# A change to a kernel

A Trainium2 kernel in raw Bass. Each change is traced through the code before it is run; then its result is given, and at the end why.

## The inputs

The reference program's inputs, by name, type and shape:

~~~text
x: float32 [2, 512, 128]
cond_1024: float32 [2, 128]
itok_BxSx2_0_63: int32 [2, 512, 2]
mask_BxS_bk0: bool [2, 512]
L0_cond_W_ada: float32 [128, 768]
L0_cond_b_ada: float32 [768]
L0_cond_Wq: float32 [128, 128]
L0_cond_bq: float32 [128]
L0_cond_Wk: float32 [128, 128]
L0_cond_bk: float32 [128]
L0_cond_Wv: float32 [128, 128]
L0_cond_bv: float32 [128]
L0_cond_Wo: float32 [128, 128]
L0_cond_bo: float32 [128]
L0_cond_W1: float32 [128, 512]
L0_cond_b1: float32 [512]
L0_cond_W2: float32 [512, 128]
L0_cond_b2: float32 [128]
L1_cond_qkv_w: float32 [128, 384]
L1_cond_qkv_b: float32 [384]
L1_cond_proj_w: float32 [128, 128]
L1_cond_proj_b: float32 [128]
L1_cond_fc1_w: float32 [128, 512]
L1_cond_fc1_b: float32 [512]
L1_cond_fc2_w: float32 [512, 128]
L1_cond_fc2_b: float32 [128]
L1_cond_ada_w: float32 [128, 768]
L1_cond_ada_b: float32 [768]
L2_cond_w_scale: float32 [128, 128]
L2_cond_w_offset: float32 [128, 128]
L2_cond_wq: float32 [128, 128]
L2_cond_wk: float32 [128, 128]
L2_cond_wv: float32 [128, 128]
L2_cond_wo: float32 [128, 128]
L2_cond_mlp_ln_scale: float32 [128]
L2_cond_w1: float32 [128, 512]
L2_cond_w2: float32 [512, 128]
L3_cond_ada_w: float32 [128, 384]
L3_cond_ada_b: float32 [384]
L3_cond_ssm_w1: float32 [128, 128]
L3_cond_ssm_b1: float32 [128]
L3_cond_ssm_w2: float32 [128, 128]
L3_cond_ssm_b2: float32 [128]
L3_cond_bwd_w1: float32 [128, 128]
L3_cond_bwd_b1: float32 [128]
L3_cond_bwd_w2: float32 [128, 128]
L3_cond_bwd_b2: float32 [128]
L3_cond_ffada_w: float32 [128, 384]
L3_cond_ffada_b: float32 [384]
L3_cond_ff_w1: float32 [128, 256]
L3_cond_ff_b1: float32 [256]
L3_cond_ff_w2: float32 [256, 128]
L3_cond_ff_b2: float32 [128]
~~~

## The kernel

This version passes the check below. Parts that the changes do not touch are left out, as marked.

~~~python
from contextlib import ExitStack
import numpy as np
import concourse.bass as bass
from concourse import mybir
F32 = mybir.dt.float32
BF16 = mybir.dt.bfloat16
I32 = mybir.dt.int32
U8 = mybir.dt.uint8
ALU = mybir.AluOpType
ACT = mybir.ActivationFunctionType
AX_X = mybir.AxisListType.X
P = 128
NB, S, D, H, HD, FF = 2, 512, 128, 16, 8, 512
T = S // P
LAYERS = 3
CHAINS = LAYERS * NB
LAST = CHAINS + NB - 1
SCORE_SCALE = [HD ** -0.5, HD ** -0.5, D ** -0.5]
EPS = [1e-5, 1e-6, 1e-5, 1e-6]
PARTS_Q = [0, 0, 0, 1, 1, 2]
PARTS_K = [0, 1, 2, 0, 1, 0]
STACK_K = 16 * len(PARTS_K)
HALVES = 2
PAIRS = H // HALVES
SPREAD = 8
MAX_COL, ZERO_COL = 6, 7
MAX_SLOTS = slice(SPREAD * 6 + MAX_COL, SPREAD * 9 + MAX_COL + 1, SPREAD)
ZERO_SLOTS = slice(SPREAD * 6 + ZERO_COL, SPREAD * 9 + ZERO_COL + 1, SPREAD)
MAX_BANKS = 3
EXP_BANKS = 4
RING_P = 16
MOD = 14
V_BIAS, V_ONE, V_BQ, V_BK, V_BV, V_B1, V_LN2, V_SSM1, V_FF1, V_TQ, V_TK, V_ZERO, V_N = 0, 14, [28, 31, 49], [29, 32, 49], [30, 33, 49], [34, 38, None], 42, 43, 45, [None, 47, 49], [None, 48, 49], 49, 50
W_Q, W_K, W_V, W_O, W_1, W_2, W_TQ, W_TK = 0, 128, 256, 384, 512, 1024, 1536, 1664
CLOCK_PRODUCTS = {"WO": 8, "W2": 6, "W2S": 6}
FIRST_PRODUCTS = [16, 2, 4]
EARLY_GATES = 1
WARM_BEATS = 4
HALF = S // 2
TH = T // 2
WHOLE = 2
QUARTERS = (3, 4)
GROUPS = H // 4
HALF_BEATS = PAIRS * TH
GROUP_BEATS = HALF_BEATS // GROUPS
QUADS = HALF_BEATS // 2
def cols_of(h):
    return slice(tiles_of(h)[0] * P, (tiles_of(h)[-1] + 1) * P)
def tiles_of(h):
    return range(T) if h == WHOLE else range(h - 1, h) if h in QUARTERS else range(h * TH, (h + 1) * TH)
def half_of(h):
    return 1 if h in QUARTERS else h
def pieces_of(k):
    return (0,) + QUARTERS if k == LAST else (0, 1)
def halves_of(h):
    return (0, 1) if h == WHOLE else (h,)
def chain_of_job_layers(k):
    return k // NB, k % NB
CHUNKS = {"W1": 4, "W1S": 2, "W1F": 2}
def max_pair_of(m):
    return 2 * (m // GROUP_BEATS) + (m % GROUP_BEATS) // TH, m % TH
def exp_pair_of(n):
    return 2 * (n // GROUP_BEATS) + n % 2, (n % GROUP_BEATS) // 2
JOBS = dict(zip("abcdefghijklq", [(k, h) for k in range(NB, CHAINS + NB) for h in pieces_of(k)]))
def with_counts(names, k, h):
    return [(name, k, h, names[:n].count(name)) for n, name in enumerate(names)]
def job_items(k, h):
    if k < NB:
        return with_counts(["ST", "XH", "TR", "K", "Q"], k, h)
    def mlp(w):
        return [w] * CHUNKS[w] + ["W2" + w[2:]]
    names = ["OT", "WO", "SX", "XH", "TR"] + mlp("W1") + ["SX", "XH", "TR"]
    if k < CHAINS:
        names += ["K", "Q", "RK", "RQ", "SQ"]
    else:
        names += ["MK"] + mlp("W1S") + ["SX", "XH", "TR"] + mlp("W1F")
    return with_counts(names, k, h)
def gelu_of(name, layer):
    return "GELU" if name == "W1S" or (name == "W1" and layer == 1) else "TANH"
def copies(k):
    return with_counts(["DK"] * 3 + ["DQ"] * 3, k, WHOLE)
def streams():
    half_jobs = range(2 * CHAINS)
    tiles = [("MAX", hc, m) for hc in half_jobs for m in range(HALF_BEATS)]
    table = {
        "E": [("EXP", hc, n, j) for hc in half_jobs for n in range(HALF_BEATS) for j in range(HALVES)],
        "m": [tile + (0,) for tile in tiles], "n": [tile + (1,) for tile in tiles],
        "S": [("SPLIT", G, 0, 0) for G in range(2 * CHAINS * GROUPS)], "R": [("ROWS", G, 0, 0) for G in range(2 * CHAINS * GROUPS)],
        "P": [("PV", i, 0, 0) for i in range(2 * CHAINS * QUADS)], "O": [("OUT", hc, 0, 0) for hc in half_jobs],
        "G": [("OG", hc, WHOLE, 0) for hc in half_jobs], "F": [("FOLD", k, WHOLE, 0) for k in range(NB, CHAINS + NB)],
        "V": [("V", k, WHOLE, 0) for k in range(1, CHAINS)], "Z": [("ZQ", k, WHOLE, 0) for k in range(NB, CHAINS)],
        "D": [item for k in range(1, CHAINS) for item in copies(k)],
        "t": with_counts(["ST", "XH", "TR", "K", "Q", "SQ"], 1, WHOLE), "w": [("WARM", n, 0, 0) for n in range(WARM_BEATS)],
        "A": [("ANG", b, WHOLE, 0) for b in range(NB)], "r": [("RED", n, WHOLE, 0) for n in range(2 * NB)], "s": [("SIN", 0, WHOLE, 0)],
        "x": [("XG0", 0, WHOLE, 0)], "y": [("GATE", 0, WHOLE, c) for c in range(EARLY_GATES, 3)],
    }
    return table | {letter: job_items(*job) for letter, job in JOBS.items()}
ORDER_TEXT = """
mnmnnmmnmSnmnRmntwnmyAwSmEEnErEwnmtwnREEmytEEEnmPEmEnntSmmEEnRVEmDnEntEmnEmEDSPnmEEnEPRmmSEDEEnAnmtPRnDEmEnEPEmEmnEEmESPnEDmEnER
DPnEErmnxPOEEmnEESPmEmEnRPmEEnGEEEmPESFEEnmnrPRmEanEEnEmESaEEPRanEmnEEPEmEmEEnPamEnEmEPnOErnEEaSGEmPRmnbamnabaabmbnEEabanEmEnbZb
ambbSmnSabbsmnRbPPEnmnaaabEmaEnmEbESnmERPRmEEEnnbbbEEEmEnPDmmEnaEEPEnbEmEEDmSPEnEEmnRPDnOEmEDEEGmESPEnDcnDEEmRFccVnEmEPEcmnmESEc
PnnEmRccnmccnmESEcmnEEEmRPEnEEmnPEEEcmnEPmEncEEPSEnmnEEPmOEmcGRSEEnmcdEncddREEnmdEFmPPnEndmEcSddmncddnmEEdEZEdnmEEPmdEEnRPnEdcEm
nESEmddddREDnEmEdmESPDEnEmEnPRDmEnEDEmPEnEEDmnEEnPOESEDmEnmVGEmEnRSPenEmFEmPRnEmEEnPEmEnEEeEmEnSPmEnEmERPnEmEEEPenEEmePnEEmEnPOm
SEnEeGmERPEEnmfeeZnmfefSenmfeEnmEfRPennmfffefnEmEfefEEmnSEfneeePRmEefmEnEEnPmESEnffffREmEEemnESPmEEnmEPDRnnEEEmEPnEmEnEPmDODEfDD
EDnEEGSmEPEngmmEEEnRPSEEmnnEVgEmEEgEnPRmngEEPmnEEmEPESEmEnmEPRnEmEgnEEmPSEEnnEmPORnmgGggmnhgEmSEnhhggmEEEnEPgmEEnRPhgmnEmhggEnEE
nmhhnmhggShnEmESZhEhnmhERgPRnEEmPhEmEnEmhhnEhhEDDhESmEnEmPRnDEnEmEDPnmEEnEDDSPmEEnEmRPOEnmEEEGEnPimSEEEinmEEEPiRmEnEEnEPEmEEmEni
SPEmEnmEPRiEnEEmnPEmnEEEnPSmEnEmEPORmniGimniimEEnSiiRnEmEmEEVjnmEEnEiPEmEnEnEPESmnEiEmRiPmnjiSiFnEmEEnRPmnPEmEmEnjSEPEmEEEnPREmE
nEmPjnmOEEnEPmESEEGnEmEPREnkjmEnEmEPnEEESPREEkEkEPEEEEiEiEPkEEEFjPiPOkjjjGjqlkkjllqqlkjqkklqjlkqllklqqqjqqljljkqklijqlqkklllqjql
jlqkjqiijjlkqkiqljqqklqlkklk
"""
def make_order():
    first = with_counts(["ST", "XH", "TR", "K", "Q", "DK", "DK", "DK", "DQ", "DQ", "DQ", "V"], 0, WHOLE)
    first[5:5] = [("SQ", 0, h, 0) for h in range(2)]
    order = first[:2] + [("ADA0", 0, WHOLE, 0)] + first[2:]
    order += [("ADA1", 0, WHOLE, 0)] + [("GATE", 0, WHOLE, c) for c in range(EARLY_GATES)] + [("POS", 0, WHOLE, 0)]
    of = {letter: iter(stream) for letter, stream in streams().items()}
    order += [next(of[letter]) for letter in "".join(ORDER_TEXT.split())]
    assert all(next(stream, None) is None for stream in of.values())
    return order
EXP_ITEMS = ("EXP", "ROWS", "TR", "K", "Q", "V", "OT", "ANG", "W1", "W1S", "W1F")
MAX_ITEMS = ("MAX", "ADA0", "ADA1", "GATE", "OG", "WO", "RK", "RQ", "W2", "W2S", "W2F")
def shared(norm):
    return norm[1] in (0, 1) and norm[0] >= NB
def next_gated(k, c):
    layer = k // NB
    return {(1, 0): ("W2", k), (1, 1): ("WO", k + NB), (2, 0): ("W2", k), (3, 1): ("W2S", k), (3, 2): ("W2F", k)}.get((layer, c))
def exp_tile(hc, n, j):
    return 32 * hc + HALVES * n + j
ORDER = make_order()
def number_uses():
    exp_use, max_use, filled, e, m = {}, {}, [], 0, 0
    for item in ORDER:
        if item[0] in EXP_ITEMS:
            exp_use[item] = e
            e += 1
        elif item[0] in MAX_ITEMS:
            max_use[item] = m
            filled.append((m,))
            m += 1
    return exp_use, max_use, filled
EXP_USE, MAX_USE, FILLED = number_uses()
FULL = {n: f + 1 for f, banks in enumerate(FILLED) for n in banks}
def previous_in_bank():
    before, latest = {}, {}
    for banks in FILLED:
        for n in banks:
            before[n] = latest.get(n % MAX_BANKS)
            latest[n % MAX_BANKS] = n
    return before
BEFORE = previous_in_bank()
def number_items(*names):
    numbers = {}
    for item in ORDER:
        if item[0] in names:
            numbers[item] = len(numbers)
    return numbers
NORM_NO = {item[1:]: n for item, n in number_items("ST", "SX").items()}
SCALED = {}
for _item in number_items("XH"):
    SCALED[_item[1:]] = max(SCALED.values(), default=0) + (1 if shared(_item[1:]) else len(tiles_of(_item[2])))
SHARED_NO = {norm: n for n, norm in enumerate(norm for norm in SCALED if shared(norm))}
COS_NO = {item: n for n, item in enumerate(i for i in number_items("K", "Q") if i[1] >= NB)}
ROPED_NO = number_items("RK", "RQ")
SPLIT_K_NO = {item[1:3]: n for n, item in enumerate(i for i in number_items("K", "RK") if i[0] == "RK" or i[1] < NB)}
SPLIT_Q_NO = {item[1:3]: n for n, item in enumerate(i for i in number_items("SQ") if i[1] > 0)}
FOLD_NO = {item[1]: n for item, n in number_items("FOLD").items()}
MASK_NO = {item[1:3]: n for item, n in number_items("MK").items()}
def norms_by_half():
    seen, slot, earlier = [[[] for t in range(T)] for _ in range(2)], {}, {}
    for k, h, c in NORM_NO:
        own = seen[k == LAST]
        slot[k, h, c] = 2 * (k == LAST) + len(own[tiles_of(h)[0]]) % 2
        earlier[k, h, c] = sorted({own[t][-2] for t in tiles_of(h) if len(own[t]) > 1})
        for t in tiles_of(h):
            own[t].append((k, h, c))
    return slot, earlier
SLOT, TWO_BEFORE = norms_by_half()
# ... lines 178 to 192 left out
GATED_NO = number_gated()
def check_plan():
    at, n = {}, 0
    for item in ORDER:
        n += 1
        at[item] = n
    def two_later(norm):
        return [key for key in NORM_NO if norm in TWO_BEFORE[key]]
# ... lines 201 to 226 left out
GATE_OF = {("WO", 1): (0, 0), ("W2", 1): (0, 1), ("WO", 2): (1, 0), ("W2", 2): (1, 1), ("W2S", 3): (2, 0), ("W2F", 3): (2, 1)}
def build(nc, ins, y):
    ctx = ExitStack()
    with ctx:
        def sb(name, shape, dt=F32):
            return ctx.enter_context(nc.sbuf_tensor(name, shape, dt))
        def sem(name):
            return ctx.enter_context(nc.semaphore(name))
# ... lines 235 to 237 left out
        k_stack = sb("k_stack", [P, NB, PAIRS, S], BF16)
# ... lines 239 to 276 left out
        half = sb("half", [P, 5])
        mx = sb("mx", [P, 2, TH, 4])
        mparts = sb("mparts", [P, 2, TH, 4, 2], BF16)
        ones_rows = sb("ones_rows", [4, S], BF16)
        mrows = sb("mrows", [8, 2, HALF], BF16)
        ang, turns = hid_12[:, 0:2], hid_12[:, 2]
        def xhat(slot, t):
            return xhat_12[:, slot, t, :] if slot < 2 else work[:, slot - 2, t * P:(t + 1) * P]
        def hT(slot):
            return hT_12[:, slot, :] if slot < 2 else work[:, slot, :]
        def hid(k, c):
            return hid_12[:, c, :] if k < LAST else rot1[:, c // 2, c % 2, :]
        pflat = probs[:, :, :].rearrange("p a b -> p (a b)")
        first_ada, rows, cwide = pflat[:, 0:2 * D], w[1][:, 0:13 * D], xg[:, 0]
        def ada(col):
            if col < 2:
                return first_ada[:, col * D:(col + 1) * D]
            return w[2][:, (col - 2) * D:(col - 1) * D] if col < 16 else w[3][:, (col - 16) * D:(col - 15) * D]
        max_ps = ctx.enter_context(nc.psum_tensor("max_ps", [P, MAX_BANKS, S], F32))
        exp_ps = ctx.enter_context(nc.psum_tensor("exp_ps", [P, EXP_BANKS, S], F32))
        pv_ps = ctx.enter_context(nc.psum_tensor("pv_ps", [P, S], F32))
        x_in = [sem(f"x{b}_in") for b in range(NB)]
        small_in, ada0_in, ada1_in, rows_in = sem("small_in"), sem("ada0_in"), sem("ada1_in"), sem("rows_in")
        w_in = [sem(f"w{n}_in") for n in range(LAYERS + 1)]
        late_in, pos_in = sem("late_in"), sem("pos_in")
        k_zero = [sem(f"k_zero{b}") for b in range(NB)]
        q_zero = [sem(f"q_zero{b}") for b in range(NB)]
        v_set = [sem(f"v_set{b}") for b in range(NB)]
        zeros_set, ones_tile_set, first_tile_set = sem("zeros_set"), sem("ones_tile_set"), sem("first_tile_set")
        ones_set = [sem(f"ones_set{b}") for b in range(NB)]
        stacked_k = [sem(f"stacked_k{b}") for b in range(NB)]
        stacked_q = [sem(f"stacked_q{b}") for b in range(NB)]
        max_full, max_read = sem("max_full"), sem("max_read")
        exp_full, exp_read = sem("exp_full"), sem("exp_read")
        max_split = sem("max_split")
        rows_in_stack = [sem(f"rows_in_stack{n}") for n in range(2)]
        quad_done, quad_out = sem("quad_done"), sem("quad_out")
        cond_ready, silu_exp, mod_ready = sem("cond_ready"), sem("silu_exp"), sem("mod_ready")
        gate_b_ready, folded = sem("gate_b_ready"), sem("folded")
        id_ready, pos_ready, ang_ready, sincos = sem("id_ready"), sem("pos_ready"), sem("ang_ready"), sem("sincos")
        stats_ready, rstd_ready, xhat_ready, xhat_pool, h_masked, mask_set = sem("stats_ready"), sem("rstd_ready"), sem("xhat_ready"), sem("xhat_pool"), sem("h_masked"), sem("mask_set")
        cos_done, roped, split_k, split_q = sem("cos_done"), sem("roped"), sem("split_k"), sem("split_q")
        first_split = [sem(f"first_split{h}") for h in range(2)]
        first_q, first_half_read = sem("first_q"), sem("first_half_read")
        xg_ready, y_out = sem("xg_ready"), sem("y_out")
        dve_step, pool_step = sem("dve_step"), sem("pool_step")
        def max_bank(n):
            return max_ps[:, n % MAX_BANKS, :]
        def exp_bank(n):
            return exp_ps[:, n % EXP_BANKS, :]
        def read_by_act(use):
            return exp_read, EXP_USE[use] + 1
        def read_by_dve(use):
            return max_read, FULL[MAX_USE[use]]
        def mlp_weights(name, layer, b):
            if name in ("W1", "W2"):
                t = w[layer - 1]
                return t[:, W_1:W_1 + FF], t[:, W_2:W_2 + FF] if (name, layer) not in GATE_OF else wg[:, b, D:D + FF]
            t = w[LAYERS]
            return (t[:, 0:256], wg[:, b, D:D + 256]) if name in ("W1S", "W2S") else (t[:, 512:768], wg[:, b, D + 256:D + 512])
        def norm_of(name, k):
            layer = k // NB
            if layer == 0 or name == "W1":
                return 0
            return 2 if name == "W1F" else 1
        def h_of(name, k, h):
            return hT(SLOT[k, h if k < NB or h != WHOLE else 0, norm_of(name, k)])
        def h_ready(name, k, h):
            c = norm_of(name, k)
            return exp_read, max(EXP_USE["TR", k, hh, c] + 1 for hh in ((WHOLE,) if k < NB else halves_of(h)))
        def set_ones(engine, b):
            cols = v_ones[:, b].rearrange("p t (a c j) e -> p (t a) c j e", c=2, j=4)
            for c in range(2):
                ins = engine.memset(cols[:, :, c, :, 16 * c + HD:16 * c + HD + 1], 1.0)
            ins.then_inc(v_set[b], 1)
        LATE = 16 * 5
        W_IN = [48, 32, 32, 32]
        def q_rows_copied(k):
            return 16 * len(PARTS_Q) * (k // NB + 1) + 16 * (k // NB)
        block = ctx.enter_context(nc.Block())
        @block.sync
        def _(sp):
# ... lines 359 to 361 left out
            for j in range(HALVES):
                sp.dma_start(vec_qk[64 * j:64 * j + 64, :], ins["vec"][j::HALVES]).then_inc(small_in, 16)
            sp.dma_start(x[:, 1], ins["x"][1].rearrange("(t p) d -> p t d", p=P)).then_inc(x_in[1], 16)
            sp.dma_start(w[2][:, 0:14 * D], ins["ada"][:, 2 * D:16 * D]).then_inc(ada1_in, 16)
            sp.dma_start(w[3][:, 0:4 * D], ins["ada"][:, 16 * D:20 * D]).then_inc(ada1_in, 16)
            sp.dma_start(rows, ins["rows"].to_broadcast([P, 13 * D])).then_inc(rows_in, 16)
            def stack(k, which, part, target, of_part, split_done, split_no, done):
                b = k % NB
                sp.wait_ge(split_done, 3 * split_no[k, WHOLE if k < NB else 1] + part + 1)
                for r in range(len(of_part)):
                    if of_part[r] == part:
                        sp.dma_start(target[r::SPREAD, b], parts[:, which, part, :]).then_inc(done[b], 16)
            def load_weights(n, cols):
                sp.dma_start(w[n][:, cols], ins[f"w{n}"][:, cols]).then_inc(w_in[n], 16)
            def background(G):
# ... lines 377 to 384 left out
                elif G == 1:
                    for j in range(HALVES):
                        sp.dma_start(rot2[64 * j:64 * j + 64], ins["rot2"][j::HALVES]).then_inc(late_in, 16)
                elif G < 4 + 2 * LAYERS:
                    if G == 4:
                        sp.wait_ge(*read_by_dve(("ADA1", 0, WHOLE, 0)))
                        sp.wait_ge(gate_b_ready, 1)
                    n = 1 + (G - 4) // 2
                    width = w[n].shape[1] // 2
                    load_weights(n, slice(width * (G % 2), width * (G % 2) + width))
            for item in ORDER:
                name, k, h, c = item
                if name == "ROWS":
                    G = k
                    hc, g = G // GROUPS, G % GROUPS
                    b = (hc // 2) % NB
                    sp.wait_ge(*read_by_act(item))
                    sp.dma_start(q_stack[MAX_SLOTS, b, 2 * g:2 * g + 2, cols_of(hc % 2)], mrows[:, G % 2, :]).then_inc(rows_in_stack[G % 2], 16)
                    background(G)
                if name == "ZQ":
                    sp.wait_ge(*read_by_act(("EXP", 2 * (k - NB) + 1, HALF_BEATS - 1, 1)))
                    sp.dma_start(q_stack[MAX_SLOTS, k % NB], k_stack[ZERO_SLOTS, k % NB]).then_inc(stacked_q[k % NB], 16)
                if name == "DK":
                    if k < NB and c == 0:
                        sp.wait_ge(k_zero[k], 1)
                        sp.wait_ge(ones_tile_set, 1)
                        sp.dma_start(k_stack[MAX_SLOTS, k], ones_rows[:, :].unsqueeze(1).to_broadcast([4, PAIRS, S])).then_inc(ones_set[k], 16)
                    stack(k, 0, c, k_stack, PARTS_K, split_k, SPLIT_K_NO, stacked_k)
                if name == "DQ":
                    if c == 0 and k == 1:
                        sp.wait_ge(q_zero[k], 1)
                    if k > 0:
                        stack(k, 1, c, q_stack, PARTS_Q, split_q, SPLIT_Q_NO, stacked_q)
                if name == "POS":
                    sp.dma_start(freq[:, :], ins["freq"]).then_inc(pos_in, 16)
                    sp.dma_start(pos_i[:, :, :], ins["pos"]).then_inc(pos_in, 16)
                    sp.wait_ge(q_zero[0], 1)
                    for r in range(len(PARTS_Q)):
                        sp.wait_ge(first_split[1], PARTS_Q[r] + 1)
                        sp.dma_start(q_stack[r::SPREAD, 0, :, HALF:S], parts[:, 1, PARTS_Q[r], HALF:S]).then_inc(stacked_q[0], 16)
                if name == "W2F":
                    b = k % NB
                    sp.wait_ge(*read_by_dve((name, k, h, 0)))
                    sp.dma_start(y[b, cols_of(h)].rearrange("(t p) d -> p t d", p=P), x[:, b, tiles_of(h)[0]:tiles_of(h)[-1] + 1]).then_inc(y_out, 16)
            sp.wait_ge(y_out, 16 * sum(len(pieces_of(CHAINS + b)) for b in range(NB)))
        @block.tensor
        def _(pe):
            def take_max(n):
                if BEFORE[n] is not None:
                    pe.wait_ge(max_read, FULL[BEFORE[n]])
            def take_exp(n):
                if n >= EXP_BANKS:
                    pe.wait_ge(exp_read, n - EXP_BANKS + 1)
            def product_by_half(out, weights, rhs):
                for j in range(HALVES):
                    mm = pe.matmul(out[64 * j:64 * j + 64, :], weights[:, j::HALVES], rhs, start=True, stop=True)
                return mm
            def half(stack, b, pair, j):
                return stack[64 * j:64 * j + 64, b, pair, :]
            def keep_clock_up(products):
                for _ in range(products):
                    pe.matmul(pv_ps[:, :], k_stack[:, 0, 0, 0:P], q_stack[:, 0, 0, :], start=True, stop=True)
            def first_products(n):
                for _ in range(n):
                    pe.matmul(pv_ps[:, :], warm[:, 0:P], warm[:, :], start=True, stop=True)
            def token_product(out, lhs, tiles, weights):
                for n, t in enumerate(tiles):
                    mm = pe.matmul(out[:, n * D:(n + 1) * D], lhs[:, t * P:(t + 1) * P], weights, start=True, stop=True)
                return mm
            def score_for_max(hc, m, j):
                n = MAX_USE["MAX", hc, m, j]
                pair, t = max_pair_of(m)
                t += TH * (hc % 2)
                b = (hc // 2) % NB
                take_max(n)
                return pe.matmul(max_bank(n), half(q_stack, b, pair, j)[:, t * P:(t + 1) * P], half(k_stack, b, pair, j), start=True, stop=True)
            def score_for_exp(hc, n, j, of_two):
                e = EXP_USE["EXP", hc, n, j]
                pair, k_tiles = exp_pair_of(n)
                b, kt = (hc // 2) % NB, TH * k_tiles + of_two
                if of_two == 0:
                    take_exp(e)
                return pe.matmul(exp_bank(e)[:, of_two * HALF:(of_two + 1) * HALF], half(k_stack, b, pair, j)[:, kt * P:(kt + 1) * P],
                                 half(q_stack, b, pair, j)[:, cols_of(hc % 2)], start=True, stop=True)
            def dense(item):
                name, k, h, c = item
                layer, b = chain_of_job_layers(k)
                cols, tiles = cols_of(h), tiles_of(h)
                if name == "ADA0":
                    n = MAX_USE[item]
# ... lines 475 to 477 left out
                    for m, col in enumerate((0, 1)):
                        mm = pe.matmul(max_bank(n)[:, 2 * m:2 * m + 2], ada(col), cond[:, :], start=True, stop=True)
                    mm.then_inc(max_full, 1)
                    first_products(FIRST_PRODUCTS[1])
# ... lines 482 to 514 left out
                elif name in ("K", "Q"):
# ... lines 516 to 519 left out
                    take_exp(n)
                    product_by_half(exp_bank(n)[:, 0:len(tiles) * P], w[layer][:, o:o + D], h_of(name, k, h)[:, cols]).then_inc(exp_full, 1)
                elif name == "V":
                    n = EXP_USE[item]
                    pe.wait_ge(*h_ready(name, k, h))
                    take_exp(n)
                    token_product(exp_bank(n), h_of(name, k, h), tiles, w[layer][:, W_V:W_V + D]).then_inc(exp_full, 1)
                elif name in ("RK", "RQ"):
                    n = MAX_USE[item]
# ... lines 529 to 531 left out
                    take_max(n)
                    product_by_half(max_bank(n)[:, 0:HALF], w[layer][:, o:o + D], h_of(name, k, h)[:, cols]).then_inc(max_full, 1)
                elif name == "ANG":
                    n = EXP_USE[item]
                    pe.wait_ge(pos_ready, 1)
                    take_exp(n)
                    product_by_half(exp_bank(n), freq[:, :], pos_f[:, k, :]).then_inc(exp_full, 1)
                elif name == "OG":
                    n = MAX_USE[item]
                    pe.wait_ge(quad_out, k + 1)
                    take_max(n)
                    for t in range(TH):
# ... lines 544 to 547 left out
                elif name == "OT":
                    n = EXP_USE[item]
                    pe.wait_ge(*read_by_dve(("OG", 2 * (k - NB) + half_of(h), WHOLE, 0)))
                    take_exp(n)
                    for tt, t in enumerate(tiles):
                        mm = pe.transpose(exp_bank(n)[:, tt * P:(tt + 1) * P], o_tok[:, half_of(h), t % TH, :], ident[:, :])
                    mm.then_inc(exp_full, 1)
                elif name == "WO":
                    n = MAX_USE[item]
                    pe.wait_ge(*read_by_act(("OT", k, h, 0)))
                    if (name, layer) in GATE_OF:
                        pe.wait_ge(folded, FOLD_NO[k] + 1)
# ... lines 560 to 562 left out
                    if (k, h) == (LAST, QUARTERS[-1]):
                        pe.wait_ge(quad_out, 2 * CHAINS)
                        keep_clock_up(CLOCK_PRODUCTS[name])
                elif name in CHUNKS:
# ... lines 567 to 574 left out
                        pe.wait_ge(w_in[LAYERS], W_IN[LAYERS])
                    w1, _ = mlp_weights(name, layer, b)
                    take_exp(n)
                    pe.matmul(exp_bank(n)[:, 0:len(tiles) * P], w1[:, c * P:(c + 1) * P], h_of(name, k, h)[:, cols], start=True, stop=True).then_inc(exp_full, 1)
                elif name[:2] == "W2":
                    n = MAX_USE[item]
                    chunks = CHUNKS["W1" + name[2:]]
                    _, w2 = mlp_weights(name, layer, b)
                    if name != "W2" or (name, layer) in GATE_OF:
                        pe.wait_ge(folded, FOLD_NO[k] + 1)
                    take_max(n)
                    for tt, t in enumerate(tiles):
                        for j in range(chunks):
                            if tt == 0:
                                pe.wait_ge(*read_by_act(("W1" + name[2:], k, h, j)))
                            mm = pe.matmul(max_bank(n)[:, tt * D:(tt + 1) * D], hid(k, j)[:, t * P:(t + 1) * P], w2[:, j * D:(j + 1) * D],
                                           start=(j == 0), stop=(j == chunks - 1))
                    mm.then_inc(max_full, 1)
                    if (k, h) == (LAST, QUARTERS[-1]) and name != "W2F":
                        keep_clock_up(CLOCK_PRODUCTS[name])
            pe.wait_ge(first_tile_set, 1)
            first_products(FIRST_PRODUCTS[0])
            for item in ORDER:
                name, k, h, c = item
                if name == "WARM":
                    for _ in range(2):
                        pe.matmul(pv_ps[:, :], k_stack[:, 0, 0, 0:P], k_stack[:, 0, 0, :], start=True, stop=True)
                elif name == "EXP":
                    hc, n, j = k, h, c
                    G = GROUPS * hc + n // GROUP_BEATS
                    if n % GROUP_BEATS == 0 and j == 0:
                        pe.wait_ge(rows_in_stack[G % 2], 16 * (G // 2 + 1))
                    score_for_exp(hc, n, j, 0)
                    score_for_exp(hc, n, j, 1).then_inc(exp_full, 1)
                elif name == "MAX":
                    hc, m, j = k, h, c
                    q, b = hc // 2, (hc // 2) % NB
                    if m == 0 and hc % 2 == 0:
                        if q < NB:
                            pe.wait_ge(ones_set[b], 16)
                        pe.wait_ge(stacked_k[b], STACK_K * (q // NB + 1))
                        pe.wait_ge(*((stacked_q[b], q_rows_copied(q)) if q > 0 else (first_q, 16 * len(PARTS_Q))))
                    elif m == 0 and q == 0:
                        pe.wait_ge(stacked_q[b], q_rows_copied(q))
                    score_for_max(hc, m, j).then_inc(max_full, 1)
                elif name == "ROWS":
                    G = k
                    n = EXP_USE[item]
                    pe.wait_ge(max_split, G + 1)
                    take_exp(n)
                    out = exp_bank(n).bitcast(BF16)
                    for t in range(TH):
                        mm = pe.transpose(out[0:8, t * P:(t + 1) * P], mparts[:, G % 2, t].rearrange("p a b -> p (a b)"), ident_bf[:, :])
                    mm.then_inc(exp_full, 1)
                elif name == "PV":
                    i = k
                    hc, g, k_tiles = i // QUADS, (i % QUADS) // 2, i % 2
                    q, b = hc // 2, (hc // 2) % NB
                    pe.wait_ge(*read_by_act(("EXP", hc, 2 * (i % QUADS) + 1, 1)))
                    if i % QUADS == 0:
                        pe.wait_ge(*read_by_act(("V", q, WHOLE, 0)))
                        if i > 0:
                            pe.wait_ge(quad_out, hc)
                    for of_two in range(2):
                        kt = TH * k_tiles + of_two
                        for j in range(4):
                            mm = pe.matmul(pv_ps[32 * j:32 * j + 32, cols_of(g // 2)], v_ones[:, b, kt, 4 * g + j, :], probs[:, (4 * i + j) % RING_P, cols_of(of_two)],
                                           start=(kt == 0 and g % 2 == 0), stop=(kt == T - 1 and g % 2 == 1))
                    mm.then_inc(quad_done, 1)
                else:
                    dense(item)
        @block.scalar
        def _(act):
# ... lines 648 to 650 left out
            def zero(t, done):
                act.activation(t, half[:, 4:5].to_broadcast([P, t.shape[1]]), ACT.Copy).then_inc(done, 1)
            def first_query(h):
                n, own, bias = EXP_USE["Q", 0, WHOLE, 0], cols_of(h), vec_qk[:, V_BQ[0]:V_BQ[0] + 1]
                act.activation(parts[:, 1, 0, own], exp_bank(n)[:, own], ACT.Identity, bias=bias).then_inc(first_split[h], 1)
                act.activation(work[:, 1, own], exp_bank(n)[:, own], ACT.Identity, bias=bias).then_inc(first_half_read if h == 0 else exp_read, 1)
            def bring_table(f):
                act.activation(table_try[:, :], half[:, 4:5], f)
            def dense(item):
# ... lines 660 to 667 left out
                elif name == "DQ" and k == 0:
# ... lines 669 to 671 left out
                    for r in range(len(PARTS_Q)):
                        if PARTS_Q[r] == c:
                            act.dma_start(q_stack[r::SPREAD, b, :, 0:HALF], parts[:, 1, c, 0:HALF]).then_inc(first_q, 16)
                    if c == 2:
                        first_query(1)
                elif name == "TR":
# ... lines 678 to 688 left out
                    act.wait_ge(exp_full, n + 1)
                    act.activation(hT(slot)[:, cols], exp_bank(n)[:, 0:width], ACT.Identity, bias=sh, scale=sc).then_inc(exp_read, 1)
                elif name in ("K", "Q"):
                    n = EXP_USE[item]
# ... lines 693 to 696 left out
                    elif k > 0:
                        act.wait_ge(split_k if name == "K" else split_q, 3 * (SPLIT_K_NO if name == "K" else SPLIT_Q_NO)[k - 1, WHOLE if k <= NB else h] + 3)
                    act.wait_ge(exp_full, n + 1)
                    if (name, k) == ("Q", 0):
                        first_query(0)
                    else:
                        act.activation(work[:, 0 if name == "K" else 1, cols], exp_bank(n)[:, 0:width], ACT.Identity, bias=vec_qk[:, col:col + 1]).then_inc(exp_read, 1)
                elif name == "OT":
                    n = EXP_USE[item]
                    col = V_BV[layer - 1]
                    act.wait_ge(exp_full, n + 1)
                    act.activation(oT[:, cols], exp_bank(n)[:, 0:width], ACT.Identity, bias=vec[:, col:col + 1]).then_inc(exp_read, 1)
                    if (k, h) == (LAST, QUARTERS[-1]):
                        bring_table(ACT.Gelu_apprx_tanh)
                elif name == "V":
# ... lines 712 to 714 left out
                    else:
                        act.wait_ge(quad_done, 2 * QUADS * (k - NB + 1))
                    act.wait_ge(exp_full, n + 1)
                    src = exp_bank(n).rearrange("p (u c j d) -> p u c j d", c=2, j=4, d=HD)
# ... lines 719 to 722 left out
                elif name in CHUNKS:
# ... lines 724 to 729 left out
                    act.wait_ge(exp_full, n + 1)
                    act.activation(hid(k, c)[:, cols], exp_bank(n)[:, 0:width], f, bias=bias).then_inc(exp_read, 1)
                    if (k, h) == (LAST, QUARTERS[-1]) and name != "W1F" and c == CHUNKS[name] - 1:
                        bring_table(ACT.Gelu if name == "W1" else ACT.Gelu_apprx_tanh)
                elif name == "ANG":
                    n = EXP_USE[item]
                    act.wait_ge(exp_full, n + 1)
                    act.activation(ang[:, k, :], exp_bank(n), ACT.Copy).then_inc(exp_read, 1)
                elif name == "SIN":
                    act.wait_ge(ang_ready, 4)
# ... lines 740 to 742 left out
            for item in ORDER:
                name, k, h, c = item
                if name == "EXP":
# ... lines 746 to 748 left out
                    if tile == 0:
                        act.wait_ge(*read_by_dve(("ADA0", 0, WHOLE, 0)))
                    if tile >= RING_P:
                        act.wait_ge(quad_done, (tile - RING_P) // 4 + 1)
                    act.activation(probs[:, tile % RING_P, :], exp_bank(e), ACT.Exp, scale=SCORE_SCALE[hc // 2 // NB]).then_inc(exp_read, 1)
                elif name == "OUT":
                    hc = k
                    act.wait_ge(quad_done, QUADS * (hc + 1))
                    if hc > 0:
                        act.wait_ge(max_full, FULL[MAX_USE[("OG", hc - 1, WHOLE, 0)]])
                    act.activation(oT_raw[:, :], pv_ps[:, :], ACT.Copy).then_inc(quad_out, 1)
                elif name == "ROWS":
                    G, n = k, EXP_USE[item]
                    act.wait_ge(exp_full, n + 1)
                    if G >= 2:
                        act.wait_ge(rows_in_stack[G % 2], 16 * (G // 2))
                    act.activation(mrows[:, G % 2, :], exp_bank(n)[0:8].bitcast(BF16)[:, 0:HALF], ACT.Copy).then_inc(exp_read, 1)
                else:
                    dense(item)
        @block.vector
        def _(dve):
            steps = [0]
            def settle(ins):
                steps[0] += 1
                ins.then_inc(dve_step, 1)
                dve.wait_ge(dve_step, steps[0])
            def statistics(b, norm):
                slot, tiles = SLOT[norm], tiles_of(norm[1])
                for t in tiles:
                    ins = dve.bn_stats(bst[:, b, t, :], x[:, b, t, :])
                settle(ins)
                for t in tiles:
                    ins = dve.bn_aggr(mv[:, slot, t, :], bst[:, b, t, :])
                ins.then_inc(stats_ready, 1)
            def split_first_k():
                src, res = work[:, 0], work[:, 4]
                dve.wait_ge(*read_by_act(("K", 0, WHOLE, 0)))
                dve.tensor_reduce(parts[:, 0, 0], src.unsqueeze(2), AX_X, ALU.max).then_inc(split_k, 1)
                dve.wait_ge(split_k, 1)
                settle(dve.tensor_tensor(res, src, parts[:, 0, 0], ALU.subtract))
                dve.tensor_reduce(parts[:, 0, 1], res.unsqueeze(2), AX_X, ALU.max).then_inc(split_k, 1)
                dve.wait_ge(split_k, 2)
                dve.tensor_tensor(parts[:, 0, 2], res, parts[:, 0, 1], ALU.subtract).then_inc(split_k, 1)
            def dense(item):
# ... lines 793 to 834 left out
                elif name == "XH":
                    slot = SLOT[item[1:]]
                    dve.wait_ge(rstd_ready, NORM_NO[item[1:]] + 1)
                    for norm in TWO_BEFORE[item[1:]]:
                        dve.wait_ge(*read_by_act(("TR",) + norm))
                    for t in tiles[:1] if shared(item[1:]) else tiles:
                        dve.tensor_scalar(xhat(slot, t), x[:, b, t, :], mv[:, slot, t, 0:1], rstd[:, slot, t:t + 1],
# ... lines 842 to 845 left out
                elif name == "MK":
                    dve.wait_ge(*read_by_act(("TR", k, h, 1)))
                    h_cols = hT(SLOT[k, h, 1])[:, cols]
                    dve.tensor_tensor(h_cols, h_cols, mask_row[:, b, cols], ALU.mult).then_inc(h_masked, 1)
# ... lines 850 to 888 left out
            dve.memset(warm[:, :].bitcast(F32), 0.0).then_inc(first_tile_set, 1)
            dve.memset(half[:, 4:5], 0.0).then_inc(zeros_set, 1)
            dve.memset(half[:, 0:T], -0.5).then_inc(id_ready, 1)
            dve.memset(ones_rows[:, :], 1.0).then_inc(ones_tile_set, 1)
            dve.memset(v_ones[:, 0], 0.0).then_inc(v_set[0], 1)
            dve.wait_ge(v_set[0], 1)
            set_ones(dve, 0)
            for item in ORDER:
                name, k, h, c = item
                if name == "SPLIT":
                    G = k
# ... lines 900 to 902 left out
                    if G >= 2:
                        dve.wait_ge(*read_by_act(("ROWS", G - 2, 0, 0)))
                    settle(dve.tensor_reduce(pt[:, :, 1:3, :], m.unsqueeze(4), AX_X, ALU.max))
                    dve.tensor_tensor(pt[:, :, 0::3, :], m, pt[:, :, 1:3, :], ALU.subtract).then_inc(max_split, 1)
                elif name == "MAX":
# ... lines 908 to 911 left out
                    dve.tensor_reduce(mx[:, G % 2, t, 2 * (pair % 2) + j:2 * (pair % 2) + j + 1], max_bank(n), AX_X, ALU.max,
                                      negate=True).then_inc(max_read, 1)
                else:
                    dense(item)
        @block.gpsimd
        def _(pool):
            steps = [0]
            def settle(ins):
                steps[0] += 1
                ins.then_inc(pool_step, 1)
                pool.wait_ge(pool_step, steps[0])
            def inv_std(norm, eps):
                slot, tiles = SLOT[norm], tiles_of(norm[1])
                own = slice(tiles[0], tiles[-1] + 1)
                pool.wait_ge(stats_ready, NORM_NO[norm] + 1)
                settle(pool.tensor_scalar(var_eps[:, slot, own], mv[:, slot, own, 1], eps, 1.0, ALU.add, ALU.mult))
                pool.tensor_tensor(rstd[:, slot, own], var_eps[:, slot, own], half[:, own], ALU.pow).then_inc(rstd_ready, 1)
            def add_bias(step, k, h):
                layer, b = chain_of_job_layers(k)
# ... lines 931 to 942 left out
            def fold(out, weights, r, gi, b, chunks):
                return pool.tensor_tensor(out.rearrange("p (j d) -> p j d", j=chunks), weights.rearrange("p (j d) -> p j d", j=chunks),
                                          gate[:, r, gi, b, :].unsqueeze(1).to_broadcast([P, chunks, D]), ALU.mult)
            def split(which, no, cols, done):
                src, res, part = work[:, which, cols], work[:, 4 + which, cols], parts[:, which, :, cols]
                pool.tensor_scalar(part[:, 0], src, 1.0, 1.0, ALU.mult, ALU.mult).then_inc(done, 1)
                pool.wait_ge(done, 3 * no + 1)
                settle(pool.tensor_tensor(res, src, part[:, 0], ALU.subtract))
                pool.tensor_scalar(part[:, 1], res, 1.0, 1.0, ALU.mult, ALU.mult).then_inc(done, 1)
                pool.wait_ge(done, 3 * no + 2)
                pool.tensor_tensor(part[:, 2], res, part[:, 1], ALU.subtract).then_inc(done, 1)
            def add_turned(item):
                name, k, h, c = item
                m, cols = 0 if name == "RK" else 1, cols_of(h)
                pool.wait_ge(*read_by_dve(item))
                pool.wait_ge(cos_done, COS_NO[name[1], k, h, 0] + 1)
                pool.tensor_tensor(work[:, m, cols], work[:, 2 + m, cols], work[:, 4 + m, cols], ALU.add).then_inc(roped, 1)
                pool.wait_ge(roped, ROPED_NO[item] + 1)
            def dense(item):
# ... lines 962 to 964 left out
                if name == "RED":
# ... lines 966 to 970 left out
                    pi = 3.1415925
                    pool.wait_ge(*read_by_act(("ANG", bb, WHOLE, 0)))
                    settle(pool.tensor_scalar(turns, ang[:, bb, :], float(1 / (2 * np.pi)), 0.25 * f, ALU.mult, ALU.add))
                    settle(pool.tensor_scalar(turns, turns, magic, magic, ALU.add, ALU.subtract))
# ... lines 975 to 984 left out
                elif name == "XH":
                    if shared(item[1:]):
                        slot, t = SLOT[item[1:]], tiles_of(h)[1]
                        pool.wait_ge(rstd_ready, NORM_NO[item[1:]] + 1)
                        for norm in TWO_BEFORE[item[1:]]:
                            pool.wait_ge(*read_by_act(("TR",) + norm))
                        pool.tensor_scalar(xhat(slot, t), x[:, b, t, :], mv[:, slot, t, 0:1], rstd[:, slot, t:t + 1],
                                           ALU.subtract, ALU.mult).then_inc(xhat_pool, 1)
# ... lines 993 to 1027 left out
                elif name in ("K", "Q") and layer > 0:
                    m = 0 if name == "K" else 1
                    cos = rot1[:, b, 1, cols] if layer == 1 else rot2[:, 1, cols]
                    if (k, h, m) == (NB, 0, 0):
                        pool.wait_ge(sincos, 1)
                        pool.wait_ge(late_in, LATE)
                    pool.wait_ge(*read_by_act(item))
                    pool.tensor_tensor(work[:, 2 + m, cols], work[:, m, cols], cos, ALU.mult).then_inc(cos_done, 1)
                elif name == "RK" or (name == "K" and k == 1):
                    if layer == 0:
                        pool.wait_ge(*read_by_act(item))
                    else:
                        add_turned(item)
# ... lines 1041 to 1045 left out
                elif name == "SQ" and k == 0:
                    src, res, part = work[:, 1, cols], work[:, 5, cols], parts[:, 1, :, cols]
                    pool.wait_ge(first_split[h], 1)
                    pool.wait_ge(*((first_half_read, 1) if h == 0 else read_by_act(("Q", k, WHOLE, 0))))
                    settle(pool.tensor_tensor(res, src, part[:, 0], ALU.subtract))
                    pool.tensor_scalar(part[:, 1], res, 1.0, 1.0, ALU.mult, ALU.mult).then_inc(first_split[h], 1)
# ... lines 1052 to 1055 left out
                elif name == "SQ":
                    if layer == 0:
                        pool.wait_ge(*read_by_act(("Q", k, h, 0)))
                    else:
                        pool.wait_ge(roped, ROPED_NO["RQ", k, h, 0] + 1)
# ... lines 1061 to 1064 left out
                elif name == "SX":
                    inv_std(item[1:], EPS[layer - 1] if c == 0 else EPS[layer])
            pool.memset(k_stack[:, 0].rearrange("p h s -> p (h s)").bitcast(F32), 0.0).then_inc(k_zero[0], 1)
            pool.memset(q_stack[:, 0].rearrange("p h s -> p (h s)").bitcast(F32), 0.0).then_inc(q_zero[0], 1)
            for item in ORDER:
# ... lines 1070 to 1075 left out
    def vecs(*cols):
        return [np.asarray(c, f).reshape(-1, P) for c in cols]
    def heads_inner(m):
        return m.reshape(m.shape[:-1] + (H, HD)).swapaxes(-1, -2).reshape(m.shape)
    def layer(wq, wk, wv, wo, w1, w2):
        return np.concatenate([heads_inner(wq), heads_inner(wk), wv, wo, w1, rows_by_tile(w2)], 1)
    def turned(m, layer):
        return heads_inner(m)[..., [partner(d, layer) * H + h for d in range(HD) for h in range(H)]]
    def partner(d, layer):
        return (d + 2 if d % 4 < 2 else d - 2) if layer == 1 else (d + 1 if d % 2 == 0 else d - 1)
    def rows_by_tile(m):
        return m.reshape(-1, P, m.shape[1]).transpose(1, 0, 2).reshape(P, -1)
    b0, b1, b3, b3f = a["L0_cond_b_ada"], a["L1_cond_ada_b"], a["L3_cond_ada_b"], a["L3_cond_ffada_b"]
    zero, one = np.zeros(P, f), np.ones(P, f)
# ... lines 1090 to 1131 left out
def kernel(**inputs):
# ... lines 1133 to 1136 left out
    for name, a in lay_out({n: np.asarray(v) for n, v in inputs.items()}).items():
        a = np.ascontiguousarray(a)
        arrays[f"in_{name}_dram"] = a
        ins[name] = nc.dram_tensor(f"in_{name}_dram", a.shape, mybir.dt.from_np(a.dtype), kind="ExternalInput").ap()
    y = nc.dram_tensor("out_0_dram", (NB, S, D), F32, kind="ExternalOutput").ap()
# ... lines 1142 to 1145 left out
~~~

## The check

Each version is built for the chip and then run in the instruction-level simulator with its race detector on. The run must end, and the outputs must be finite and agree with the reference within bounds. A version can fail by a data race, a semaphore race, a deadlock, NaN or inf, wrong values, a read of memory that it has not written, or a refusal by the build. The simulator fills memory that was never written with NaN and refuses most reads of bytes that still belong to an earlier tile. The race detector takes semaphore waits and drains, with what follows from them, as order. Queue order serves between TensorE's matmuls and transposes, except in the row-tile case below; on another engine it does not order a compute instruction's write after an earlier compute instruction's read, whatever the distance. It also counts as data races, when nothing orders them, two engines on one PSUM bank and 32-partition quadrant, reads included; two matmuls from different row tiles of one tiling mode into one bank and quadrant; and two Pool instructions in which different Q7 cores both read or both write the same 16 partitions, the cores being counted from each operand's start partition. A wait on an engine's compute instruction covers its earlier compute instructions. Most reads of SBUF or PSUM bytes last written under another tensor's name are refused, padding included.

## Change 1, to the kernel above

~~~diff
--- before.py
+++ after.py
@@ -35,7 +35,7 @@
 CLOCK_PRODUCTS = {"WO": 8, "W2": 6, "W2S": 6}
 FIRST_PRODUCTS = [16, 2, 4]
 EARLY_GATES = 1
-WARM_BEATS = 4
+BESIDE_BEATS = 7
 HALF = S // 2
 TH = T // 2
 WHOLE = 2
@@ -90,23 +90,23 @@
         "G": [("OG", hc, WHOLE, 0) for hc in half_jobs], "F": [("FOLD", k, WHOLE, 0) for k in range(NB, CHAINS + NB)],
         "V": [("V", k, WHOLE, 0) for k in range(1, CHAINS)], "Z": [("ZQ", k, WHOLE, 0) for k in range(NB, CHAINS)],
         "D": [item for k in range(1, CHAINS) for item in copies(k)],
-        "t": with_counts(["ST", "XH", "TR", "K", "Q", "SQ"], 1, WHOLE), "w": [("WARM", n, 0, 0) for n in range(WARM_BEATS)],
+        "t": with_counts(["ST", "XH", "TR", "K", "Q", "SQ"], 1, WHOLE),
         "A": [("ANG", b, WHOLE, 0) for b in range(NB)], "r": [("RED", n, WHOLE, 0) for n in range(2 * NB)], "s": [("SIN", 0, WHOLE, 0)],
         "x": [("XG0", 0, WHOLE, 0)], "y": [("GATE", 0, WHOLE, c) for c in range(EARLY_GATES, 3)],
     }
     return table | {letter: job_items(*job) for letter, job in JOBS.items()}
 ORDER_TEXT = """
-mnmnnmmnmSnmnRmntwnmyAwSmEEnErEwnmtwnREEmytEEEnmPEmEnntSmmEEnRVEmDnEntEmnEmEDSPnmEEnEPRmmSEDEEnAnmtPRnDEmEnEPEmEmnEEmESPnEDmEnER
-DPnEErmnxPOEEmnEESPmEmEnRPmEEnGEEEmPESFEEnmnrPRmEanEEnEmESaEEPRanEmnEEPEmEmEEnPamEnEmEPnOErnEEaSGEmPRmnbamnabaabmbnEEabanEmEnbZb
-ambbSmnSabbsmnRbPPEnmnaaabEmaEnmEbESnmERPRmEEEnnbbbEEEmEnPDmmEnaEEPEnbEmEEDmSPEnEEmnRPDnOEmEDEEGmESPEnDcnDEEmRFccVnEmEPEcmnmESEc
-PnnEmRccnmccnmESEcmnEEEmRPEnEEmnPEEEcmnEPmEncEEPSEnmnEEPmOEmcGRSEEnmcdEncddREEnmdEFmPPnEndmEcSddmncddnmEEdEZEdnmEEPmdEEnRPnEdcEm
-nESEmddddREDnEmEdmESPDEnEmEnPRDmEnEDEmPEnEEDmnEEnPOESEDmEnmVGEmEnRSPenEmFEmPRnEmEEnPEmEnEEeEmEnSPmEnEmERPnEmEEEPenEEmePnEEmEnPOm
-SEnEeGmERPEEnmfeeZnmfefSenmfeEnmEfRPennmfffefnEmEfefEEmnSEfneeePRmEefmEnEEnPmESEnffffREmEEemnESPmEEnmEPDRnnEEEmEPnEmEnEPmDODEfDD
-EDnEEGSmEPEngmmEEEnRPSEEmnnEVgEmEEgEnPRmngEEPmnEEmEPESEmEnmEPRnEmEgnEEmPSEEnnEmPORnmgGggmnhgEmSEnhhggmEEEnEPgmEEnRPhgmnEmhggEnEE
-nmhhnmhggShnEmESZhEhnmhERgPRnEEmPhEmEnEmhhnEhhEDDhESmEnEmPRnDEnEmEDPnmEEnEDDSPmEEnEmRPOEnmEEEGEnPimSEEEinmEEEPiRmEnEEnEPEmEEmEni
-SPEmEnmEPRiEnEEmnPEmnEEEnPSmEnEmEPORmniGimniimEEnSiiRnEmEmEEVjnmEEnEiPEmEnEnEPESmnEiEmRiPmnjiSiFnEmEEnRPmnPEmEmEnjSEPEmEEEnPREmE
-nEmPjnmOEEnEPmESEEGnEmEPREnkjmEnEmEPnEEESPREEkEkEPEEEEiEiEPkEEEFjPiPOkjjjGjqlkkjllqqlkjqkklqjlkqllklqqqjqqljljkqklijqlqkklllqjql
-jlqkjqiijjlkqkiqljqqklqlkklk
+mnmnnmmnmSnmnRmntnmyASmEEnErEnmtnREEmytEEEnmPEmEnntSmmEEnRVEmDnEntEmnEmEDSPnmEEnEPRmmSEDEEnAnmtPRnDEmEnEPEmEmnEEmESPnEDmEnERDPnE
+ErmnxPOEEmnEESPmEmEnRPmEEnGEEEmPESFEEnmnrPRmEanEEnEmESaEEPRanEmnEEPEmEmEEnPamEnEmEPnOErnEEaSGEmPRmnbamnabaabmbnEEabanEmEnbZbambb
+SmnSabbsmnRbPPEnmnaaabEmaEnmEbESnmERPRmEEEnnbbbEEEmEnPDmmEnaEEPEnbEmEEDmSPEnEEmnRPDnOEmEDEEGmESPEnDcnDEEmRFccVnEmEPEcmnmESEcPnnE
+mRccnmccnmESEcmnEEEmRPEnEEmnPEEEcmnEPmEncEEPSEnmnEEPmOEmcGRSEEnmcdEncddREEnmdEFmPPnEndmEcSddmncddnmEEdEZEdnmEEPmdEEnRPnEdcEmnESE
+mddddREDnEmEdmESPDEnEmEnPRDmEnEDEmPEnEEDmnEEnPOESEDmEnmVGEmEnRSPenEmFEmPRnEmEEnPEmEnEEeEmEnSPmEnEmERPnEmEEEPenEEmePnEEmEnPOmSEnE
+eGmERPEEnmfeeZnmfefSenmfeEnmEfRPennmfffefnEmEfefEEmnSEfneeePRmEefmEnEEnPmESEnffffREmEEemnESPmEEnmEPDRnnEEEmEPnEmEnEPmDODEfDDEDnE
+EGSmEPEngmmEEEnRPSEEmnnEVgEmEEgEnPRmngEEPmnEEmEPESEmEnmEPRnEmEgnEEmPSEEnnEmPORnmgGggmnhgEmSEnhhggmEEEnEPgmEEnRPhgmnEmhggEnEEnmhh
+nmhggShnEmESZhEhnmhERgPRnEEmPhEmEnEmhhnEhhEDDhESmEnEmPRnDEnEmEDPnmEEnEDDSPmEEnEmRPOEnmEEEGEnPimSEEEinmEEEPiRmEnEEnEPEmEEmEniSPEm
+EnmEPRiEnEEmnPEmnEEEnPSmEnEmEPORmniGimniimEEnSiiRnEmEmEEVjnmEEnEiPEmEnEnEPESmnEiEmRiPmnjiSiFnEmEEnRPmnPEmEmEnjSEPEmEEEnPREmEnEmP
+jnmOEEnEPmESEEGnEmEPREnkjmEnEmEPnEEESPREEkEkEPEEEEiEiEPkEEEFjPiPOkjjjGjqlkkjllqqlkjqkklqjlkqllklqqqjqqljljkqklijqlqkklllqjqljlqk
+jqiijjlkqkiqljqqklqlkklk
 """
 def make_order():
     first = with_counts(["ST", "XH", "TR", "K", "Q", "DK", "DK", "DK", "DQ", "DQ", "DQ", "V"], 0, WHOLE)
@@ -310,7 +310,7 @@
         exp_full, exp_read = sem("exp_full"), sem("exp_read")
         max_split = sem("max_split")
         rows_in_stack = [sem(f"rows_in_stack{n}") for n in range(2)]
-        quad_done, quad_out = sem("quad_done"), sem("quad_out")
+        quad_done, quad_out, beside_done = sem("quad_done"), sem("quad_out"), sem("beside_done")
         cond_ready, silu_exp, mod_ready = sem("cond_ready"), sem("silu_exp"), sem("mod_ready")
         gate_b_ready, folded = sem("gate_b_ready"), sem("folded")
         id_ready, pos_ready, ang_ready, sincos = sem("id_ready"), sem("pos_ready"), sem("ang_ready"), sem("sincos")
@@ -433,6 +433,8 @@
                 if BEFORE[n] is not None:
                     pe.wait_ge(max_read, FULL[BEFORE[n]])
             def take_exp(n):
+                if n == EXP_USE["V", 0, WHOLE, 0] + EXP_BANKS:
+                    pe.wait_ge(beside_done, HALVES * BESIDE_BEATS)
                 if n >= EXP_BANKS:
                     pe.wait_ge(exp_read, n - EXP_BANKS + 1)
             def product_by_half(out, weights, rhs):
@@ -447,6 +449,10 @@
             def first_products(n):
                 for _ in range(n):
                     pe.matmul(pv_ps[:, :], warm[:, 0:P], warm[:, :], start=True, stop=True)
+            def product_beside(j):
+                pe.wait_ge(*read_by_act(("V", 0, WHOLE, 0)))
+                out = exp_bank(EXP_USE["V", 0, WHOLE, 0]) if j == 1 else pv_ps[:, :]
+                pe.matmul(out, half(k_stack, 0, 0, j)[:, 0:P], half(k_stack, 0, 0, j), start=True, stop=True).then_inc(beside_done, 1)
             def token_product(out, lhs, tiles, weights):
                 for n, t in enumerate(tiles):
                     mm = pe.matmul(out[:, n * D:(n + 1) * D], lhs[:, t * P:(t + 1) * P], weights, start=True, stop=True)
@@ -596,10 +602,7 @@
             first_products(FIRST_PRODUCTS[0])
             for item in ORDER:
                 name, k, h, c = item
-                if name == "WARM":
-                    for _ in range(2):
-                        pe.matmul(pv_ps[:, :], k_stack[:, 0, 0, 0:P], k_stack[:, 0, 0, :], start=True, stop=True)
-                elif name == "EXP":
+                if name == "EXP":
                     hc, n, j = k, h, c
                     G = GROUPS * hc + n // GROUP_BEATS
                     if n % GROUP_BEATS == 0 and j == 0:
@@ -617,6 +620,8 @@
                     elif m == 0 and q == 0:
                         pe.wait_ge(stacked_q[b], q_rows_copied(q))
                     score_for_max(hc, m, j).then_inc(max_full, 1)
+                    if hc == 0 and m < BESIDE_BEATS:
+                        product_beside(1 - j)
                 elif name == "ROWS":
                     G = k
                     n = EXP_USE[item]
~~~

### Trace

1. The hunks, in order.
- `WARM_BEATS = 4` becomes `BESIDE_BEATS = 7`.
- Stream `"w"` leaves `streams()`; `ORDER_TEXT` is rewrapped.
- New semaphore `beside_done`.
- `take_exp` gains a wait on `beside_done` at use `EXP_USE["V",0,WHOLE,0] + EXP_BANKS`.
- New `product_beside(j)`: waits on `exp_read`, reads `k_stack[64j:64j+64, 0, 0]`, writes V's exp bank (j=1) or `pv_ps` (j=0), increments `beside_done`.
- The `WARM` branch on PE goes; it wrote `pv_ps`.
- `MAX` calls `product_beside(1 - j)` for `hc == 0`, `m < 7`.

2. Order text. The old head `...RmntwnmyAwSmEEnErEwnmtwnREE` holds the four `w`. The new head is `...RmntnmyASmEEnErEnmtnREE`. Line 1 now ends with `DPnE`, the old start of line 2. The last line drops `jlqk` to the line above. The seams fit a shift of four letters, so the assert in `make_order` holds. `WARM` was in neither `EXP_ITEMS` nor `MAX_ITEMS`, so no use number moves. The removed branch held no wait and no increment. The body of `check_plan` is left out.

3. Use numbers. The prologue is ST, XH, ADA0, TR, K, Q, SQ, SQ, DK×3, DQ×3, V, ADA1, GATE, POS.
- Exp uses: TR 0, K 1, Q 2, V 3. V sits in exp bank 3, `read_by_act(V)` is `exp_read >= 4`, and the new wait is at use 7.
- Max uses: ADA0 0, ADA1 1, GATE 2, first MAX 3.
- PSUM stays 3 + 4 + 1 = 8 banks; nothing is allocated.
- The printed semaphores number 63, now 64, against the 256 on the core, of which some are reserved.

4. Can the wait for 14 be met? With `HALF_BEATS = 16` and `GROUP_BEATS = 4`, the PE walk is m0 n0 m1 n1 n2 m2 m3 n3 m4 (S) n4 m5 n5, R (exp 4), m6 n6, (ST), n7 m7, GATE, ANG (exp 5), m8, EXP j=0 (exp 6), EXP j=1 (exp 7). Each of m0..m6 and n0..n6 adds one product. After m0 one is issued, after n3 eight, after n6 fourteen; n7 and m7 add none. All 14 = `HALVES * BESIDE_BEATS` are issued before use 7. Use 7 reaches `take_exp(e)` through `score_for_exp` with `of_two == 0`, so the wait is emitted once. Only PE increments `beside_done`, each increment sits on a matmul, and 14 is the full total, so no other set of increments can meet it.

5. Can `exp_read >= 4` after m0 close a cycle? ACT alone raises it: TR to 1, K to 2, `first_query(1)` to 3 at DQ `c == 2`, V to 4. V needs `exp_full >= 4`, which `token_product(...).then_inc(exp_full, 1)` gives before m0 in the PE queue. The ACT items ahead of V are prologue items, and m0 already waits for the `first_q` copies that ACT issues among them. `first_query(1)` has no wait in its printed body. `v_set[0]` is raised by DVE before its loop. The ACT waits for DQ, for V with k < NB, and V's increment are left out. On the printed lines, nothing ACT does up to V needs a PE instruction later than m0.

6. Operands. For both operands the start partition is 64j and K is 64. `lhsT` is [64, 128] and `rhs` is [64, 512] bf16 in SBUF. The output is [128, 512] fp32, exactly one bank, starting at partition 0. This is row tile (64j, 0), with matching start partitions as the Trainium skill's page "TensorE: Matmul & The Clock Gate" requires.

7. Who writes `k_stack[:, 0]` before the first read? Pool zeroes all of it under that name (`k_zero[0]`). SP waits `k_zero[k] >= 1`, copies ones to partitions 54, 62, 70, 78 (`ones_set`), then issues six copies to `r::8`, r = 0..5 (`stacked_k`, 96). At m0, PE waits `ones_set[0] >= 16` and `stacked_k[0] >= STACK_K` = 96, both full counts, before the first product. All bytes are defined and finite. The next writer is DK for k = 2. It waits on `split_k` from Pool, which follows ACT's read of K for k = 2, which follows a PE matmul far later in the queue. A wait on that matmul covers the 14 products.

8. Exp bank 3 against ACT. Could a product overwrite V's result while ACT reads it? The first one (after m0, j = 1) stands behind `pe.wait_ge(*read_by_act(("V", 0, WHOLE, 0)))`, so the read is complete. The same chain orders it after the V matmuls. Uses 4, 5 and 6 take banks 0, 1 and 2. The next ACT read of bank 3 is use 7, behind `exp_full >= 8`, raised by a matmul that follows the wait for 14. The two matmuls of use 7 have `start=True` and cover columns 0:256 and 256:512, so no filler value survives.

9. Row tiles on one bank. The Trainium skill's page "PSUM — Partial Sum Buffer" states that two row tiles of one tiling mode writing one bank and quadrant collide.
- After m (row tile 0, a max bank), the product is row tile 64 into exp bank 3.
- After n (row tile 64, a max bank), the product is row tile 0 into `pv_ps`.
- Exp bank 3 thus receives seven writes, all from row tile 64; `pv_ps` receives seven, all from row tile 0. Queue order serves within each set.
- The neighbouring scores go to max banks 0, 1, 2 in turn, never to those two banks. ROWS writes exp bank 0.
- Use 7 is itself j = 1, row tile 64, and also waits for all 14.

10. `pv_ps` before and after. Earlier writers are `first_products`, K = 128 from partition 0. The calls at the start and after ADA0 precede the V matmuls, so `exp_read >= 4` covers them. The place of `FIRST_PRODUCTS[2]` is left out; by the printed `first_products` it is a full-height matmul from row 0, so it is no second 64-row tile. The first PV comes after use 7 in the PE queue, hence after the wait for 14. It has `start=True` at `kt == 0, g == 0` in each of the four quadrants, which clears the bits the fillers set in the whole bank, and g = 2 has `start=True` again for columns 256:512. ACT's first read, OUT for hc = 0, waits `quad_done >= 8`. The fillers reach no output.

11. Weighing. The count of 14 matches the walk, the new waits can be met, the operands are legal and written, and each filler bank sees a single row tile. The riskiest new access is the write into exp bank 3 between V's evacuation and use 7. It is closed in front by `pe.wait_ge(*read_by_act(("V", 0, WHOLE, 0)))` and behind by `pe.wait_ge(beside_done, HALVES * BESIDE_BEATS)`. The remaining doubt lies in the unseen `check_plan` and the unseen third `first_products` call. The version is expected to pass.

Verdict before the run: it passes the check (chance of passing: 88 in 100).

### Result

The version passed the check. It also gave the right result on a Trainium2 chip.

## Why change 1 passed

A near version failed with a data race:

~~~text
PsumBankConflict: PSUM bank conflict (core 0): PE WRITE(pv_ps) and the earlier PE WRITE(pv_ps) both use PSUM bank 7, partitions 0-31, and nothing orders them: the earlier instruction is PE instruction #55 and engine PE is only synchronized with PE instructions through #48. PSUM collision: two Tensor Engine matmuls from different row tiles (stationary operands at SBUF partitions 64 and 0, tiling mode 64x128) write the same PSUM bank quadrant (partitions 0-127 and 0-127) without ordering. The PE array runs different row tiles of one tiling mode concurrently; on trn2 this is NRT error 1004 (PSUM_COLLISION) at 4 or more fp32 columns per matmul and silently wrong sums at 1-2 columns.
[cut]
~~~

From that version to this one:

~~~diff
--- before.py
+++ after.py
@@ -311,5 +311,5 @@
         max_split = sem("max_split")
         rows_in_stack = [sem(f"rows_in_stack{n}") for n in range(2)]
-        quad_done, quad_out = sem("quad_done"), sem("quad_out")
+        quad_done, quad_out, beside_done = sem("quad_done"), sem("quad_out"), sem("beside_done")
         cond_ready, silu_exp, mod_ready = sem("cond_ready"), sem("silu_exp"), sem("mod_ready")
         gate_b_ready, folded = sem("gate_b_ready"), sem("folded")
@@ -434,4 +434,6 @@
                     pe.wait_ge(max_read, FULL[BEFORE[n]])
             def take_exp(n):
+                if n == EXP_USE["V", 0, WHOLE, 0] + EXP_BANKS:
+                    pe.wait_ge(beside_done, HALVES * BESIDE_BEATS)
                 if n >= EXP_BANKS:
                     pe.wait_ge(exp_read, n - EXP_BANKS + 1)
@@ -449,6 +451,7 @@
                     pe.matmul(pv_ps[:, :], warm[:, 0:P], warm[:, :], start=True, stop=True)
             def product_beside(j):
-                for _ in range(2):
-                    pe.matmul(pv_ps[:, j * HALF:(j + 1) * HALF], half(k_stack, 0, 0, j)[:, 0:P], half(k_stack, 0, 0, j)[:, 0:HALF], start=True, stop=True)
+                pe.wait_ge(*read_by_act(("V", 0, WHOLE, 0)))
+                out = exp_bank(EXP_USE["V", 0, WHOLE, 0]) if j == 1 else pv_ps[:, :]
+                pe.matmul(out, half(k_stack, 0, 0, j)[:, 0:P], half(k_stack, 0, 0, j), start=True, stop=True).then_inc(beside_done, 1)
             def token_product(out, lhs, tiles, weights):
                 for n, t in enumerate(tiles):
~~~

The 14 filler products are 64-row matmuls. `half(k_stack, 0, 0, j)` starts at partition 0 or 64, so the two values of `j` are two row tiles. The deciding rule is that different row tiles of one tiling mode must not write one PSUM bank and quadrant unordered, and queue order does not order them. The Trainium skill's page "PSUM — Partial Sum Buffer" states it, and the message agrees (error 1004 at 4 or more fp32 columns).

The line that keeps it right is `out = exp_bank(EXP_USE["V", 0, WHOLE, 0]) if j == 1 else pv_ps[:, :]`. Seven products from partition 64 go to exp bank 3, and seven from partition 0 go to `pv_ps`. The borrowed bank is free because `pe.wait_ge(*read_by_act(("V", 0, WHOLE, 0)))` comes first.

The near version wrote `pv_ps[:, j * HALF:(j + 1) * HALF]` for both `j`. The columns are disjoint, but they share bank 7, with stationary operands at partitions 64 and 0 as the message reports. The pair is likely the fillers after the first two `MAX` items, with #55 a `j == 1` product. The removed `WARM` matmuls also wrote `pv_ps`, but with all 128 rows, so queue order served there.

The trace in hindsight. Step 9 decided it: "Exp bank 3 thus receives seven writes, all from row tile 64; `pv_ps` receives seven, all from row tile 0". Step 8 closed the clash with ACT's read of V.

Steps 5 and 8 rested on left-out ACT lines: V's `exp_read` increment and EXP's `exp_full` wait. Step 7 rested on Pool's left-out `split_k` call for k = 2. Step 10 left the place of `FIRST_PRODUCTS[2]` open, and step 2 left `check_plan` open. The passing check settles these doubts for the build and the race detector; the chip run separately gave the right result.

To carry over. When added matmuls use 64-row operands from different start partitions, list the PSUM bank that each row tile writes. Give each row tile its own bank or put a semaphore wait between them, since disjoint columns of one bank do not separate them.
